# A change to a kernel

A Trainium2 kernel in raw Bass. Each change is traced through the code before it is run; then its result is given, and at the end why.

## The inputs

From the reference program:

~~~python
kernel_name = 'mk_decoder_postln_d1_seqx_r4_3a9f37'
~~~

The reference program's inputs, by name, type and shape:

~~~text
x: float32 [4, 512, 512]
ctx_2048: float32 [4, 512, 512]
L0_attn_Wq: float32 [512, 512]
L0_attn_Wkv_down: float32 [512, 128]
L0_attn_Wk_up: float32 [128, 512]
L0_attn_Wv_up: float32 [128, 512]
L0_xattn_W_qkv: float32 [1536, 512]
L0_xattn_W_o: float32 [512, 512]
L0_xattn_beta_q: float32 []
L0_xattn_beta_k: float32 []
L0_xattn_gate: float32 []
L0_xattn_log_tau: float32 []
L0_ffn_Wg: float32 [8, 512, 512]
L0_ffn_Wu: float32 [8, 512, 512]
L0_ffn_Wd: float32 [8, 512, 512]
L0_ffn_Ga: float32 [2, 512, 64]
L0_ffn_Gb: float32 [2, 64, 512]
L0_ffn_Ua: float32 [2, 512, 64]
L0_ffn_Ub: float32 [2, 64, 512]
L0_ffn_Da: float32 [2, 512, 64]
L0_ffn_Db: float32 [2, 64, 512]
L0_ffn_Wr: float32 [512, 8]
L0_ffn_temperature: float32 [1]
~~~

## The kernel

This version passes the check below. Parts that the changes do not touch are left out, as marked.

~~~python
import math
from contextlib import ExitStack
import numpy as np
import concourse.bass as bass
from concourse import mybir
from concourse.alu_op_type import AluOpType as ALU
ACT = mybir.ActivationFunctionType
AX = mybir.AxisListType.X
F32 = mybir.dt.float32
F16 = mybir.dt.float16
BF16 = mybir.dt.bfloat16
P = 128
B, S, D = 4, 512, 512
H, HD, NOPE = 16, 32, 8
ROPE = HD - NOPE
LAT = 128
E, F, R = 8, 512, 64
NL = 2
TOPK = 54
TT = S // P
DT = D // P
# ... lines 22 to 26 left out
SX = 16.0
SW = 64.0
SQ = 4.0
SV = 16.0
SP = 1024.0
SM = 16.0
SNM = 64.0
# ... lines 34 to 76 stand in the diff
    row.5 turn.4 fold.3 row.6 turn.5 fold.4 row.7 fold.5
# ... lines 78 to 90 stand in the diff
    return [u for u in seq if u[0] not in kinds]
A_FIN = [("res", t) for t in range(TT)] + [("ln", 0)]
# ... lines 93 to 121 left out
B_BANK = {"aT": (3, 0, 2, 3),
# ... lines 123 to 131 left out
B_NEXT = ("wo", "cT", "A", "CW", "xT", "sc")
def bank_before(bank, seq, n, earlier):
    at = lambda u: bank[u[0]][u[1]] if u[0] in bank else None
# ... lines 135 to 158 left out
PART = {1: "A", 5: "E", 6: "A", 2: "D", 7: "A", 3: "E", 4: "C"}
W_BLK = {1: 0, 2: 1, 4: 2, 5: 3, 6: 4, 7: 5, 3: 6}
X_BLK = {1: 0, 2: 1, 3: 3, 5: 4, 7: 5, 6: 6, 4: 7}
M_BLK = {1: 0, 2: 1, 4: 2, 5: 3, 6: 4, 7: 5, 3: 6}
# ... lines 163 to 171 left out
class Chain:
    def __init__(self, eng, sem, base=0):
        self.eng, self.sem, self.base, self.n = eng, sem, base, 0
    def link(self, ins, wait=None):
        self.n += 1
        ins.then_inc(self.sem, 1)
        (wait or self.eng.wait_ge)(self.sem, self.base + self.n)
    def step(self, ins):
        self.n += 1
        ins.then_inc(self.sem, 1)
    def passed(self, wait=None):
        (wait or self.eng.wait_ge)(self.sem, self.base + self.n)
def decoder(nc, a):
    ctx = ExitStack()
    def sem(name):
        return ctx.enter_context(nc.semaphore(name))
    def sb(stack, name, shape, dt=F32):
        return stack.enter_context(nc.sbuf_tensor(name, shape, dt))
    with ctx:
        banks = ctx.enter_context(nc.psum_tensor("banks", [P, 8, 512], F32))
# ... lines 192 to 208 left out
        sa = ctx.enter_context(ExitStack())
        x_in = sb(sa, "x_in", [P, TT, D])
        xT = sb(sa, "xT", [P, 2, DT, S], F16)
        cT = sb(sa, "cT", [P, 2, S], F16)
        wq = sb(sa, "wq", [P, 2, DT, D], F16)
        wkvd = sb(sa, "wkvd", [P, 2, DT, LAT], F16)
        wku = sb(sa, "wku", [P, 2, D], F16)
        wvu = sb(sa, "wvu", [P, 2, D], F16)
        rows = sb(sa, "rows", [P, 4, H, HD])
        turn_a = sb(sa, "turn_a", [P, H, ROPE // 2, 2])
        turn_b = sb(sa, "turn_b", [P, H, ROPE // 2, 2])
# ... lines 220 to 233 stand in the diff
        rsum = sb(sa, "rsum", [P, G, TT])
# ... lines 235 to 244 stand in the diff
        qflat = qcT[:, :, :].rearrange("p h s -> p (h s)")
        kflat = kcT[0:R, :, :].rearrange("p h s -> p (h s)")
        la_raw = qflat[:, 0:3072].bitcast(F32).rearrange("p (n t r) -> p n t r", n=6, t=4)
        laT = qflat[0:R, 3072:5120].rearrange("p (a h n) -> p a h n", a=2, h=2)
        lb_raw = kflat[:, 0:6144].bitcast(F32).rearrange("p (n d) -> p n d", n=6)
        lb16 = kflat[:, 6144:8192].rearrange("p (a h n) -> p a h n", a=2, h=2)
        sa.close()
# ... lines 252 to 288 left out
        w_fold = nc.dram_tensor("w_fold", (2, 3, D, F), F32, kind="Internal").ap()
        w_loaded = [sem(f"w_loaded{n}") for n in range(4)]
        cossin_loaded = sem("cossin_loaded")
        consts = sem("consts")
# ... lines 293 to 295 left out
        x_loaded = sem("x_loaded")
        res_loaded = sem("res_loaded")
# ... lines 298 to 303 stand in the diff
        cat_hi = sem("cat_hi")
        cat_lo = sem("cat_lo")
# ... lines 306 to 308 left out
        st_ready = sem("st_ready")
        exp_done = sem("exp_done")
        p_hi = sem("p_hi")
        p_lo_pool = sem("p_lo_pool")
        p_lo_dve = sem("p_lo_dve")
        norm_step = sem("norm_step")
        res_read = sem("res_read")
        comb_step = sem("comb_step")
# ... lines 317 to 339 left out
        b_ln = sem("b_ln")
        b_rstd = sem("b_rstd")
# ... lines 342 to 349 stand in the diff
        lora_lo = sem("lora_lo")
        lora_mm = sem("lora_mm")
# ... lines 352 to 381 left out
        def a_bank(u):
            return banks[:, A_BANK[u[0]][u[1]], :]
        def a_count(b, u):
# ... lines 385 to 390 stand in the diff
            return b * 4 + (u[1] + 1)
        def upto(b, u):
# ... lines 393 to 449 left out
        K3 = 3 * HD
        LORA = [("Ga", "Gb"), ("Ua", "Ub"), ("Da", "Db")]
        WN = ["Wg", "Wu", "Wd"]
        block = ctx.enter_context(nc.Block())
        @block.sync
        def _(sp):
            def load_x(dst, b, done):
                sp.dma_start(dst[:, :, :], a["x"][b].rearrange("(t p) d -> p t d", p=P)).then_inc(done, 16)
            load_x(x_in, 0, x_loaded)
            sp.dma_start(raw_wq, a["Wq"].rearrange("(t p) n -> p t n", p=P)).then_inc(w_loaded[0], 16)
            sp.dma_start(raw_kvd, a["Wkv"].rearrange("(t p) n -> p t n", p=P)).then_inc(w_loaded[1], 16)
            sp.dma_start(raw_ku, a["Wku"]).then_inc(w_loaded[2], 16)
            sp.dma_start(raw_vu, a["Wvu"]).then_inc(w_loaded[3], 16)
# ... lines 463 to 470 stand in the diff
            sp.dma_start(wr_raw[:, :, :], a["Wr"].rearrange("(t p) e -> p t e", p=P)).then_inc(s_loaded, 16)
            for n, name in enumerate(("gate", "beta_q", "beta_k", "log_tau")):
                sp.dma_start(coef[:, n:n + 1], a[name].partition_broadcast(P)).then_inc(s_loaded, 16)
            sp.dma_start(temp[:, 0:1], a["temperature"].partition_broadcast(P)).then_inc(s_loaded, 16)
            def move_values(b, half):
                heads = slice(half * 8, half * 8 + 8)
                sp.wait_ge(a_ready["pv"], a_upto(b - 1, ("pv", half * 8 + 7)))
                sp.dma_start(vcat[:, heads], vnext[:, heads]).then_inc(v_moved[half], 16)
            sp.wait_ge(a_ready["xT"], a_upto(0, ("xT", DT - 1)))
            load_x(x_in, 1, x_loaded)
            def store_fold(n):
                sp.wait_ge(lora_added, 4 * (n + 1))
                sp.dma_start(w_fold[n // 3, n % 3].rearrange("(t p) n -> p t n", p=P), w_raw[n])\
# ... lines 484 to 486 left out
            sp.wait_ge(a_drained["v"], a_upto(0, ("v", TT - 1)))
# ... lines 488 to 502 left out
            sp.wait_ge(a_drained["v"], a_upto(B - 1, ("v", TT - 1)))
            move_values(B - 1, 0)
            move_values(B - 1, 1)
            def load_x1(b):
# ... lines 507 to 513 stand in the diff
            load_context(0)
# ... lines 515 to 517 left out
            sp.wait_ge(st_ready, B * H + FREE)
# ... lines 519 to 526 left out
            def load_slice(q):
                e, m, f = SLICES[q]
                src = w_fold[e, m] if e < NL else a[WN[m]][e]
                if m < 2:
                    src = src.rearrange("(t p) (h i n) -> i p t h n", p=P, h=2, i=2)[f]
                    dst = stage[:, q % 2].rearrange("p (t h n) -> p t h n", t=4, h=2)
# ... lines 533 to 553 left out
        def _(pool):
            for s in [max_done, st_ready, exp_done, p_lo_pool, p_lo_dve, roped, cat_lo, nm_ready, v_moved[0], v_moved[1], comb_done, res_read,
                      att_ready, x2_kept] + \
                    [d[k] for d in (a_ready, a_drained) for k in A_PER] + [d[k] for d in (b_ready, b_drained) for k in B_BANK] + \
                    [b_low[k] for k in COPIED]:
                pool.sem_inc(s, FREE)
            for t in (identf, ident16, identb):
                pool.memset(t[:, :], 0.0).then_inc(consts, 1)
            pool.memset(mask_qk[:, :], 0.0).then_inc(consts, 1)
            pool.memset(mask_kq[:, :], 0.0).then_inc(consts, 1)
# ... lines 564 to 571 stand in the diff
            pool.affine_select(out=mask_qk[:, :], in_=mask_qk[:, :], compare_op=ALU.is_ge, fill=NEG, base=0,
                               pattern=[[-1, P]], channel_multiplier=1).then_inc(consts, 1)
# ... lines 574 to 580 stand in the diff
                               pattern=[[0, H // G], [-1, G], [0, S]], channel_multiplier=1).then_inc(own_rows, 1)
            pool.wait_ge(own_rows, 2)
            pool.wait_ge(cossin_loaded, 16)
            def heads(seq, b, nxt):
                for k, i in seq:
                    if k == "rope":
# ... lines 587 to 590 left out
                        for j, dst in ((0, turn_a), (1, turn_b)):
                            cs = cossin[:, j, t].unsqueeze(1).to_broadcast([P, H, ROPE // 2, 2])
                            nc.gpsimd.tensor_tensor(dst[:, :, :, :], pair, cs, ALU.mult).then_inc(roped, 1)
                        pool.wait_ge(roped, n * 4 + (2 + FREE))
                        half = NOPE + ROPE // 2
                        nc.gpsimd.tensor_tensor(rows[:, i % 4, :, NOPE:half], turn_a[:, :, :, 0], turn_a[:, :, :, 1],
                                                ALU.subtract).then_inc(roped, 1)
# ... lines 598 to 606 stand in the diff
            heads(own_part(A_POOL, A_NEXT), B - 1, None)
            def cross(seq, nxt):
                for k, t in seq:
                    dst = {"cT": cxT, "A": kq, "CW": cw}[k]
                    pool.wait_ge(b_hi[k], count(nxt, (k, t)))
                    nc.gpsimd.tensor_tensor(dst[:, 1, t, :], copyf[:, COPIED[k][t], :], dst[:, 0, t, :], ALU.subtract)\
# ... lines 613 to 696 left out
        def _(pe):
            def three(out, l, r, n, done=None):
                for i in range(n):
                    for j, (x, y) in enumerate(((0, 0), (0, 1), (1, 0))):
                        mm = nc.tensor.matmul(out, l(x, i), r(y, i), start=(i == 0 and j == 0),
                                              stop=(i == n - 1 and j == 2))
# ... lines 703 to 709 stand in the diff
                        continue
                    u = (k, i)
                    own = nxt if k in A_NEXT else b
                    if k in A_BANK:
                        bank, done = a_bank(u), a_ready[A_KIND.get(k, k)]
                        v, before = bank_before(A_BANK, seq, n, earlier)
                        if v is not None:
                            of = nxt if v[0] in A_NEXT else b
                            pe.wait_ge(a_drained[A_KIND.get(v[0], v[0])], a_upto(of - 1 if before else of, v))
                    if k == "xT":
                        if i == 0:
                            pe.wait_ge(x_loaded, own * 16 + 16)
                        for t in range(TT):
                            mm = nc.tensor.transpose(bank[:, t * P:(t + 1) * P], x_in[:, t, i * P:(i + 1) * P], identf[:, :])
# ... lines 724 to 728 left out
                    elif k == "row":
# ... lines 730 to 735 left out
                        else:
                            if i == 1:
                                pe.wait_ge(w_lo, 4)
                                pe.wait_ge(a_drained["c"], a_upto(own, ("c", 0)))
                            three(bank, lambda x, j: cT[:, x, ts], lambda y, j: wku[:, y, :], 1, done)
                    elif k == "v":
# ... lines 742 to 760 stand in the diff
                            nc.tensor.matmul(max_ps[:, o:o + w], qcT[0:K3, i, t * P:(t + 1) * P], kcT[0:K3, i, 0:w],
                                             start=True, stop=False)
                            mm = nc.tensor.matmul(max_ps[:, o + w - P:o + w], identb[:, :], mask_qk[:, :],
                                                  start=False, stop=True)
                        mm.then_inc(max_ready, 1)
                    elif k in ("mT", "mTn"):
                        pe.wait_ge(nm_ready, own * (H // G) + (i + 1 + FREE))
                        out = bank.bitcast(F16)
                        for t in range(TT):
                            mm = nc.tensor.transpose(out[:, t * P:(t + 1) * P], nm16[:, t, :], ident16[:, :])
                        mm.then_inc(done, 1)
                    elif k == "bk":
# ... lines 773 to 776 left out
                        pe.wait_ge(exp_done, own * H + (i + FREE))
                        for t in range(TT):
                            w = S - t * P
                            o = OFF[TT - t]
                            nc.tensor.matmul(st_ps[:, o:o + w], kcT[0:K3 + G, i, t * P:(t + 1) * P],
                                             qcT[0:K3 + G, i, t * P:S], start=True, stop=False)
# ... lines 783 to 802 stand in the diff
                    mm = nc.tensor.transpose(banks[0:R, 4 + n % 2, t * P:(t + 1) * P], la_raw[:, n, t, :], identf[:, :])
                mm.then_inc(la_turned, 1)
# ... lines 805 to 811 left out
            for u in A_START_PE:
                if u[0] == "turn":
                    turn_factor(u[1])
                elif u[0] == "fold":
                    low_rank(u[1])
# ... lines 817 to 826 stand in the diff
                heads(A_PE, b, b + 1, A_PE)
# ... lines 828 to 834 stand in the diff
                    u = (k, t)
                    own = nxt if k in B_NEXT else b
                    if k in B_BANK:
                        v, before = bank_before(B_BANK, seq, n, earlier)
                        if v is not None:
                            of = nxt if v[0] in B_NEXT else b
                            pe.wait_ge(b_drained[v[0]], upto(of - 1 if before else of, v))
                        bank = b_bank(u)
                    if k == "cT":
                        if t == 0:
                            pe.wait_ge(ctx_loaded, own * 16 + 16)
                        for i in range(4):
                            mm = nc.tensor.transpose(bank[:, i * P:(i + 1) * P], c_raw[:, i, t * P:(t + 1) * P], identf[:, :])
# ... lines 848 to 913 left out
            for r, (kind, n, f) in enumerate(C_ROUNDS):
                e, p = n // 2, n % 2
                for m, x in STEPS:
# ... lines 917 to 928 left out
                    if kind == "in":
# ... lines 930 to 933 left out
                        mm = product(banks[:, bank, :], lambda h, i: w16[x][:, f, h, W_BLK[m], i], lambda h, i: xc[:, p, h, X_BLK[m], i],
                                     2, first, True)
                    else:
# ... lines 937 to 940 left out
                        for t in range(2):
                            ts = slice((2 * x + t) * P, (2 * x + t + 1) * P)
                            mm = product(banks[:, bank, t * 256:(t + 1) * 256], lambda h, i: mid16[:, (2 * n + i) % 3, h, M_BLK[m], ts],
                                         lambda h, i: wd16[:, h, D_BLK[m], i], 2, first and t == 0, t == 1)
                    mm.then_inc(c_mm, 1)
        @block.scalar
# ... lines 947 to 953 stand in the diff
                    own = nxt if k in A_NEXT else b
                    was = None if b is None else b - 1
                    if k in ("xT", "c", "row", "v", "pv"):
                        act.wait_ge(a_ready[k], a_upto(own, u))
# ... lines 958 to 961 left out
                    elif k == "c":
                        act.wait_ge(a_ready["v"], a_upto(own - 1, ("v", TT - 1)))
                        scaled(cT[:, 0, :], a_bank(u), 1.0 / SW).then_inc(a_hi[k], 1)
                    elif k == "row":
                        act.wait_ge(cat_lo, own * (2 * TT) + (i - 3 + FREE))
                        scaled(rows[:, i % 4], a_bank(u).rearrange("p (h n) -> p h n", h=H), SQ / (SX * SW))\
                            .then_inc(a_drained[k], 1)
                    elif k == "v":
# ... lines 970 to 987 stand in the diff
                        g = own * H + i
                        act.wait_ge(exp_done, g + (1 + FREE))
                        act.wait_ge(a_ready["pv"], g + (FREE - 1))
                        scaled(phi[:, i % 2, :], pf[:, i % 2, :], 1.0).then_inc(p_hi, 1)
# ... lines 992 to 998 stand in the diff
                        nc.scalar.activation(lnv[:, 0:TT], mv[:, 0:TT, 1], ACT.Ln, bias=eps[:, 0:1]).then_inc(ln_done, 1)
                        act.wait_ge(ln_done, was + 1)
                        nc.scalar.activation(rstd[:, 0:TT], lnv[:, 0:TT], ACT.Exp, scale=-0.5).then_inc(rstd_ready, 1)
            heads(next_part(A_ACT, A_NEXT)[:DT], None, 0)
            for n, (w, raw) in enumerate(((wq, raw_wq), (wkvd, raw_kvd), (wku, raw_ku), (wvu, raw_vu))):
# ... lines 1004 to 1010 stand in the diff
                act.wait_ge(la_turned, n + 1)
                scaled(laT[:, n % 2, 0, :], banks[0:R, 4 + n % 2, :], SW).then_inc(lora_hi, 1)
            for u in A_START_ACT:
                if u[0] == "fold":
# ... lines 1015 to 1017 left out
                else:
                    heads([u], None, 0)
            heads(own_part(A_ACT, ("res", "ln")), 0, 1)
# ... lines 1021 to 1027 stand in the diff
            heads(last[at:], B - 1, None)
            act.wait_ge(s_loaded, 96)
            nc.scalar.activation(coef[:, 4:5], coef[:, 0:1], ACT.Exp, scale=-1.0).then_inc(coef_act, 1)
            nc.scalar.activation(coef[:, 5:6], coef[:, 3:4], ACT.Exp).then_inc(coef_act, 1)
            scaled(wr16[:, :, 0:E], wr_raw[:, :, :], SW).then_inc(wr_step, 1)
# ... lines 1033 to 1194 left out
        @block.vector
        def _(dve):
# ... lines 1197 to 1203 stand in the diff
            def refine(chain, n0, n1):
                y, t, v = rstd[:, n0:n1], nwt[:, n0:n1], mv[:, n0:n1, 1]
                chain.link(tt_(t, y, y, ALU.mult))
                chain.link(stt(out=t, in0=v, scalar=EPS, in1=t, op0=ALU.add, op1=ALU.mult))
                chain.link(ts_(t, t, -0.5, 1.5, ALU.mult, ALU.add))
                chain.link(tt_(y, y, t, ALU.mult))
            def heads(seq, b, nxt):
                for k, i in seq:
                    u = (k, i)
                    own = nxt if k in A_NEXT else b
                    if k in ("xT", "c", "v"):
                        dve.wait_ge(a_hi[k], a_count(own, u))
                        if k == "xT":
                            ins = low(xT[:, 1, i, :], a_bank(u), xT[:, 0, i, :], SX)
# ... lines 1218 to 1236 stand in the diff
                        g = own * H + i
                        if i % G == 0:
                            dve.wait_ge(nm_ready, own * (H // G) + (i // G + FREE))
# ... lines 1240 to 1244 left out
                        if i % G == G - 1:
                            dve.wait_ge(max_done, g * 4 + (4 + FREE))
                            dve.wait_ge(a_ready["mT"], own * (H // G) + (i // G + FREE))
                            ts_(nm16[:, :, K3:K3 + G], nmf[:, :, :], 1.0 / SNM, None, ALU.mult).then_inc(nm_ready, 1)
                    elif k in ("mT", "mTn"):
                        dve.wait_ge(a_ready["mT"], a_upto(own, u))
                        dve.wait_ge(st_ready, (own - 1) * H + (i * G + G + FREE))
                        src = a_bank(u).bitcast(F16)[K3:K3 + G, 0:S]
# ... lines 1253 to 1270 stand in the diff
                        dve.wait_ge(comb_done, b * (H // G) + FREE)
                        dve.wait_ge(res_loaded, was * 16 + 16)
                        row = resid[:, was * TT + i, :]
                        stt(out=row, in0=att[:, i, :], scalar=1.0 / SV, in1=x_res[:, i, :], op0=ALU.mult, op1=ALU.add)\
# ... lines 1275 to 1278 left out
                    elif k == "ln":
# ... lines 1280 to 1283 left out
                        for t in range(TT):
                            row = resid[:, was * TT + t, :]
# ... lines 1286 to 1547 left out
            for r, (kind, n, f) in enumerate(C_ROUNDS):
# ... lines 1549 to 1558 left out
                else:
                    add(r, n)
# ... lines 1561 to 1563 left out
            moments(2)
# ... lines 1565 to 1571 stand in the diff
COEF_STEPS = 7
# ... lines 1573 to 1602 left out
~~~

## The check

Each version is built for the chip and then run in the instruction-level simulator with its race detector on. The run must end, and the outputs must be finite and agree with the reference within bounds. A version can fail by a data race, a semaphore race, a deadlock, NaN or inf, wrong values, a read of memory that it has not written, or a refusal by the build. The simulator fills memory that was never written with NaN and refuses most reads of bytes that still belong to an earlier tile. The race detector takes semaphore waits and drains, with what follows from them, as order. Queue order serves between TensorE's matmuls and transposes, except in the row-tile case below; on another engine it does not order a compute instruction's write after an earlier compute instruction's read, whatever the distance. It also counts as data races, when nothing orders them, two engines on one PSUM bank and 32-partition quadrant, reads included; two matmuls from different row tiles of one tiling mode into one bank and quadrant; and two Pool instructions in which different Q7 cores both read or both write the same 16 partitions, the cores being counted from each operand's start partition. A wait on an engine's compute instruction covers its earlier compute instructions. Most reads of SBUF or PSUM bytes last written under another tensor's name are refused, padding included.

## Change 1, to the kernel above

~~~diff
--- before.py
+++ after.py
@@ -34,43 +34,45 @@
 G = 4
 TRI = sum((i + 1) * P for i in range(TT))
 OFF = {4: 0, 3: 512, 1: 896, 2: 1024}
-A_NEXT = ("xT", "c", "row", "rope", "rhi", "rlo", "v", "cat0", "bqn", "maxn", "mTn")
+A_NEXT = ("xT", "c", "row", "rope", "rhi", "rlo", "v", "q0", "k0", "bqn", "maxn", "mTn")
 A_KIND = {"mTn": "mT"}
-A_PER = {"xT": DT, "c": 1, "row": 2 * TT, "v": TT, "cat0": 2 * TT, "cat1": 2 * TT, "mT": H // G, "pv": H}
+A_PER = {"xT": DT, "c": 1, "row": 2 * TT, "v": TT, "q0": TT, "k0": TT, "q1": TT, "k1": TT, "mT": H // G, "pv": H}
 A_BANK = {"xT": (6, 7, 6, 7),
-          "cat1": (6, 7, 6, 7, 7, 7, 6, 6),
+          "q1": (6, 6, 7, 6),
+          "k1": (7, 7, 7, 6),
           "row": (6, 7, 7, 7, 6, 7, 6, 7),
           "c": (6,),
           "pv": (7, 7, 7, 7, 6, 6, 7, 6, 6, 6, 7, 7, 7, 7, 7, 7),
           "mT": (None, 6, 7, 7),
           "v": (6, 6, 6, 6),
-          "cat0": (6, 7, 6, 6, 7, 7, 7, 6),
+          "q0": (6, 6, 7, 7),
+          "k0": (7, 6, 7, 6),
           "mTn": (6,)}
 def steps(text):
     return [(k, int(i)) for k, i in (word.split(".") for word in text.split())]
 A_PE = steps("""
-    xT.0 xT.1 bk.0 bq.5 cat1.0 cat1.1 xT.2 xT.3 bk.1 cat1.2 bq.6 cat1.3 row.0 cat1.4 bk.2 cat1.5 c.0 pv.0 bq.7
-    cat1.6 row.1 bk.3 cat1.7 row.2 mT.1 bq.8 pv.1 v.0 row.3 bk.4 bq.9 pv.2 row.4 bq.10 v.1 pv.3 bq.11 bk.5 v.2
-    row.5 bq.12 row.6 bk.6 mT.2 pv.4 bq.13 row.7 bk.7 cat0.0 bq.14 cat0.1 pv.5 bk.8 cat0.2 pv.6 cat0.3 bk.9
-    cat0.4 bq.15 pv.7 cat0.5 bk.10 pv.8 cat0.6 cat0.7 bk.11 mT.3 pv.9 bqn.0 bk.12 pv.10 bqn.1 bk.13 pv.11 bk.14
+    xT.0 xT.1 bk.0 bq.5 q1.0 k1.0 xT.2 xT.3 bk.1 q1.1 bq.6 k1.1 row.0 q1.2 bk.2 k1.2 c.0 pv.0 bq.7
+    q1.3 row.1 bk.3 k1.3 row.2 mT.1 bq.8 pv.1 v.0 row.3 bk.4 bq.9 pv.2 row.4 bq.10 v.1 pv.3 bq.11 bk.5 v.2
+    row.5 bq.12 row.6 bk.6 mT.2 pv.4 bq.13 row.7 bk.7 q0.0 bq.14 k0.0 pv.5 bk.8 q0.1 pv.6 k0.1 bk.9
+    q0.2 bq.15 pv.7 k0.2 bk.10 pv.8 q0.3 k0.3 bk.11 mT.3 pv.9 bqn.0 bk.12 pv.10 bqn.1 bk.13 pv.11 bk.14
     pv.12 bqn.2 bk.15 pv.13 bqn.3 v.3 pv.14 mTn.0 bqn.4 pv.15
 """)
 A_ACT = steps("""
-    xT.0 xT.1 exp.0 xT.2 xT.3 exp.1 hi.0 hi.1 row.0 exp.2 c.0 pv.0 hi.2 row.1 rhi.0 exp.3 row.2 rhi.1 pv.1 hi.3
+    xT.0 xT.1 exp.0 k1.0 xT.2 xT.3 exp.1 hi.0 k1.1 hi.1 row.0 k1.2 exp.2 c.0 pv.0 hi.2 row.1 k1.3 rhi.0 exp.3 row.2 rhi.1 pv.1
     row.3 v.0 exp.4 rhi.2 hi.4 pv.2 row.4 rhi.3 v.1 ln.0 pv.3 v.2 row.5 exp.5 rhi.4 hi.5 row.6 rhi.5 exp.6 pv.4
-    hi.6 row.7 exp.7 rhi.6 pv.5 hi.7 exp.8 pv.6 hi.8 rhi.7 exp.9 pv.7 hi.9 exp.10 pv.8 hi.10 exp.11 hi.11 pv.9
-    exp.12 pv.10 hi.12 exp.13 pv.11 hi.13 exp.14 pv.12 hi.14 exp.15 pv.13 hi.15 v.3 pv.14 pv.15
+    hi.6 row.7 exp.7 rhi.6 k0.0 pv.5 exp.8 pv.6 k0.1 hi.8 rhi.7 exp.9 pv.7 k0.2 hi.9 exp.10 pv.8 hi.10 k0.3 exp.11 pv.9
+    exp.12 pv.10 hi.12 exp.13 pv.11 hi.13 exp.14 pv.12 hi.14 exp.15 pv.13 v.3 pv.14 pv.15
 """)
 A_DVE = steps("""
-    xT.0 xT.1 cat1.0 cat1.1 max.5 xT.2 xT.3 cat1.2 res.0 cat1.3 lo.0 cat1.4 max.6 cat1.5 res.1 c.0 lo.1 cat1.6
-    max.7 cat1.7 res.2 mT.1 rlo.0 lo.2 max.8 lo.3 rlo.1 v.0 max.9 rlo.2 res.3 max.10 v.1 lo.4 rlo.3 max.11 v.2
-    ln.0 max.12 rlo.4 mT.2 lo.5 max.13 lo.6 cat0.0 rlo.5 cat0.1 max.14 cat0.2 lo.7 comb.0 cat0.3 cat0.4 max.15
-    lo.8 rlo.6 cat0.5 rlo.7 lo.9 cat0.6 cat0.7 lo.10 mT.3 maxn.0 lo.11 comb.1 lo.12 maxn.1 comb.2 lo.13 maxn.2
-    lo.14 maxn.3 v.3 lo.15 mTn.0 maxn.4 comb.3
+    xT.0 xT.1 q1.0 max.5 xT.2 xT.3 q1.1 res.0 lo.0 q1.2 max.6 res.1 c.0 q1.3
+    max.7 res.2 mT.1 rlo.0 max.8 rlo.1 v.0 max.9 rlo.2 res.3 max.10 v.1 lo.4 rlo.3 max.11 v.2
+    ln.0 max.12 rlo.4 mT.2 max.13 lo.6 q0.0 rlo.5 max.14 q0.1 comb.0 q0.2 max.15
+    lo.8 rlo.6 rlo.7 q0.3 mT.3 maxn.0 comb.1 lo.12 maxn.1 comb.2 maxn.2
+    lo.14 maxn.3 v.3 mTn.0 maxn.4 comb.3
 """)
 A_POOL = steps("""
-    lo.0 rope.0 lo.1 rope.1 lo.2 rope.2 rope.3 lo.3 rope.4 lo.4 rope.5 lo.5 rope.6 lo.6 rope.7 lo.7 lo.8 lo.9
-    lo.10 lo.11 lo.12 lo.13 lo.14 lo.15
+    rope.0 lo.1 rope.1 lo.2 rope.2 rope.3 rope.4 rope.5 lo.5 rope.6 rope.7 lo.9
+    lo.10 lo.13
 """)
 A_START_PE = steps("""
     xT.0 xT.1 xT.2 xT.3 turn.0 turn.1 row.0 c.0 row.1 fold.0 row.2 v.0 row.3 turn.2 fold.1 row.4 v.1 turn.3 fold.2 v.2
@@ -78,13 +80,16 @@
 """)
 A_START_ACT = steps("""
     fold.0 fold.1 row.0 c.0 row.1 rhi.0 row.2 rhi.1 row.3 v.0 fold.2 rhi.2 row.4 rhi.3 v.1 fold.3 v.2 row.5 rhi.4 fold.4
-    row.6 rhi.5 fold.5 row.7 rhi.6 rhi.7 v.3
+    row.6 rhi.5 fold.5 row.7 rhi.6 rhi.7 k0.0 k0.1 k0.2 k0.3 v.3
 """)
 A_START_DVE = steps("""
     half.0 half.1 c.0 rlo.0 rlo.1 fold.0 v.0 rlo.2 half.2 fold.1 v.1 rlo.3 half.3 fold.2 v.2 rlo.4 half.4 fold.3 rlo.5
-    half.5 fold.4 fold.5 cat0.0 cat0.1 cat0.2 cat0.3 cat0.4 rlo.6 cat0.5 rlo.7 cat0.6 cat0.7 maxn.0 maxn.1 maxn.2
+    half.5 fold.4 fold.5 q0.0 q0.1 q0.2 rlo.6 rlo.7 q0.3 maxn.0 maxn.1 maxn.2
     maxn.3 v.3 mTn.0 maxn.4
 """)
+LOW_DVE = (0, 4, 6, 8, 12, 14)
+LOW_POOL = (1, 2, 5, 9, 10, 13)
+HALVED = sorted(LOW_DVE + LOW_POOL)
 def next_part(seq, kinds):
     return [u for u in seq if u[0] in kinds]
 def own_part(seq, kinds):
@@ -220,14 +225,18 @@
         cossin = sb(sa, "cossin", [P, 2, TT, ROPE // 2, 2])
         cat = sb(sa, "cat", [P, 2 * TT, H, 3, HD], F16)
         vnext = sb(sa, "vnext", [P, H, TT, 66], F16)
+        vnext_halved = vnext[:, :, :, :].rearrange("p (g j) t n -> p g j t n", j=G)[:, :, 0:G - 1]
+        vnext_whole = vnext[:, :, :, :].rearrange("p h t n -> p (h t n)").bitcast(F32).rearrange("p (g j t n) -> p g j t n", j=G, t=TT, n=HD + 1)[:, :, G - 1]
         nm16 = sb(sa, "nm16", [P, TT, P], F16)
         qcT = sb(sa, "qcT", [P, H, S], F16)
         kcT = sb(sa, "kcT", [P, H, S], F16)
         vcat = sb(sa, "vcat", [P, H, TT, 66], F16)
+        vcat_whole = vcat[:, :, :, :].rearrange("p h t n -> p (h t n)").bitcast(F32).rearrange("p (h t n) -> p h t n", h=H, t=TT)
         pf = sb(sa, "pf", [P, 2, TRI])
         phi = sb(sa, "phi", [P, 2, TRI], F16)
         plo = sb(sa, "plo", [P, 2, TRI], F16)
-        osb = sb(sa, "osb", [P, 2, G, TT, 65])
+        osb = sb(sa, "osb", [P, 2, G, TT, HD + 1])
+        raw_small = sb(sa, "raw_small", [P, 1024])
         nmf = sb(sa, "nmf", [P, TT, G])
         mask_qk = sb(sa, "mask_qk", [P, P], BF16)
         mask_kq = sb(sa, "mask_kq", [P, P], BF16)
@@ -235,10 +244,9 @@
         x_res = sb(sa, "x_res", [P, TT, D])
         att = sb(sa, "att", [P, TT, D])
         raw_wq = pf[:, :, :].rearrange("p a n -> p (a n)")[:, 0:DT * D].rearrange("p (t n) -> p t n", t=DT)
-        raw_osb = osb[:, :, :, :, :].rearrange("p a h t n -> p (a h t n)")
-        raw_kvd = raw_osb[:, 0:DT * LAT].rearrange("p (t n) -> p t n", t=DT)
-        raw_ku = raw_osb[:, 512:1024]
-        raw_vu = raw_osb[:, 1024:1536]
+        raw_kvd = osb[:, :, :, :, :].rearrange("p a h t n -> p (a h t n)")[:, 0:DT * LAT].rearrange("p (t n) -> p t n", t=DT)
+        raw_ku = raw_small[:, 0:512]
+        raw_vu = raw_small[:, 512:1024]
         w_top = sb(sa, "w_top", [P, 3, 4, 512])
         w_cat = vcat[:, :, :, :].rearrange("p h t n -> p (h t n)").bitcast(F32)[:, 0:2048].rearrange("p (t n) -> p t n", t=4)
         w_raw = [w_cat, w_top[:, 0], w_top[:, 1], w_top[:, 2], x_res[:, :, :], att[:, :, :]]
@@ -298,6 +306,7 @@
         a_ready = {k: sem(f"a_{k}_ready") for k in A_PER}
         a_hi = {k: sem(f"a_{k}_hi") for k in ("xT", "c", "v")}
         a_drained = {k: sem(f"a_{k}_drained") for k in A_PER}
+        v_whole = sem("v_whole")
         v_moved = [sem(f"v_moved{k}") for k in range(2)]
         comb_done = sem("comb_done")
         roped = sem("roped")
@@ -342,8 +351,7 @@
         x2_written = sem("x2_written")
         x1_fetched = sem("x1_fetched")
         x2_kept = sem("x2_kept")
-        la_loaded = [sem(f"la{n}_loaded") for n in range(6)]
-        lb_loaded = [sem(f"lb{n}_loaded") for n in range(6)]
+        factors_loaded = [sem(f"factors{n}_loaded") for n in range(6)]
         wf_loaded = [sem(f"wf{n}_loaded") for n in range(6)]
         la_turned = sem("la_turned")
         lora_hi = sem("lora_hi")
@@ -385,6 +393,11 @@
             return b * A_PER[A_KIND.get(u[0], u[0])] + (u[1] + 1)
         def a_upto(b, u):
             return b * A_PER[A_KIND.get(u[0], u[0])] + (u[1] + 1 + FREE)
+        def wait_low(eng, b, i):
+            if i in LOW_DVE:
+                eng.wait_ge(p_lo_dve, b * len(LOW_DVE) + (LOW_DVE.index(i) + 1 + FREE))
+            elif i in LOW_POOL:
+                eng.wait_ge(p_lo_pool, b * len(LOW_POOL) + (LOW_POOL.index(i) + 1 + FREE))
         def b_bank(u):
             return banks[:, B_BANK[u[0]][u[1]], :]
         def count(b, u):
@@ -463,8 +476,8 @@
             sp.dma_start(cossin[:, :, :, :, :], a["cossin"]).then_inc(cossin_loaded, 16)
             for n in range(6):
                 la, lb = (a[name][n // 3] for name in LORA[n % 3])
-                sp.dma_start(la_raw[:, n], la.rearrange("(t p) r -> p t r", p=P)).then_inc(la_loaded[n], 16)
-                sp.dma_start(lb_raw[:, n], lb).then_inc(lb_loaded[n], 16)
+                sp.dma_start(la_raw[:, n], la.rearrange("(t p) r -> p t r", p=P)).then_inc(factors_loaded[n], 16)
+                sp.dma_start(lb_raw[:, n], lb).then_inc(factors_loaded[n], 16)
                 if n % 2:
                     for k in (n - 1, n):
                         sp.dma_start(w_raw[k], a[WN[k % 3]][k // 3].rearrange("(t p) n -> p t n", p=P)).then_inc(wf_loaded[k], 16)
@@ -507,7 +520,8 @@
                 sp.dma_start(x1row[:, :, :], resid[:, bass.ds(b * TT, TT), :]).then_inc(x1_fetched, 16)
             def load_context(b):
                 sp.dma_start(c_raw[:, :, :], a["ctx"][b].rearrange("(t p) d -> p t d", p=P)).then_inc(ctx_loaded, 16)
-            sp.wait_ge(a_ready["cat1"], a_upto(B - 1, ("cat1", 2 * TT - 1)))
+            for k in ("q1", "k1"):
+                sp.wait_ge(a_ready[k], a_upto(B - 1, (k, TT - 1)))
             for half in range(2):
                 sp.wait_ge(v_moved[half], B * 16 + FREE)
             sp.dma_start(raw_q[:, :, :], a["W_qkv"][0:D].rearrange("(t p) n -> p t n", p=P)).then_inc(bq_loaded, 16)
@@ -564,8 +578,9 @@
             pool.memset(eps[:, :], EPS).then_inc(consts, 1)
             pool.memset(negc[:, :], -GOLDEN_CENTER).then_inc(consts, 1)
             pool.memset(nm16[:, :, :], 0.0).then_inc(consts, 1)
-            pool.memset(vnext[:, :, :, 64:66], 1.0).then_inc(consts, 1)
-            pool.wait_ge(consts, 9)
+            pool.memset(vnext_halved[:, :, :, :, HD:HD + 1], 1.0).then_inc(consts, 1)
+            pool.memset(vnext_whole[:, :, :, HD:HD + 1], 1.0).then_inc(consts, 1)
+            pool.wait_ge(consts, 10)
             for t in (identf, ident16, identb):
                 pool.affine_select(out=t[:, :], in_=t[:, :], compare_op=ALU.not_equal, fill=1.0, base=0,
                                    pattern=[[-1, P]], channel_multiplier=1).then_inc(consts, 1)
@@ -574,7 +589,7 @@
             pool.affine_select(out=mask_kq[:, :], in_=mask_kq[:, :], compare_op=ALU.is_ge, fill=NEG, base=0,
                                pattern=[[1, P]], channel_multiplier=-1).then_inc(consts, 1)
             own_row = kcT[K3:K3 + G, :, :].rearrange("p (g j) n -> p g j n", j=G)
-            pool.wait_ge(consts, 14)
+            pool.wait_ge(consts, 15)
             pool.memset(kcT[K3:K3 + G, :, :], 0.0).then_inc(own_rows, 1)
             pool.wait_ge(own_rows, 1)
             pool.affine_select(out=own_row, in_=own_row, compare_op=ALU.not_equal, fill=SNM, base=0,
@@ -598,9 +613,8 @@
                         nc.gpsimd.tensor_tensor(rows[:, i % 4, :, half:HD], turn_b[:, :, :, 1], turn_b[:, :, :, 0],
                                                 ALU.add).then_inc(roped, 1)
                     elif k == "lo":
-                        pool.wait_ge(p_hi, b * H + (i + 1))
-                        nc.gpsimd.tensor_tensor(plo[:, i % 2, 0:POOL_COLS], pf[:, i % 2, 0:POOL_COLS],
-                                                phi[:, i % 2, 0:POOL_COLS], ALU.subtract).then_inc(p_lo_pool, 1)
+                        pool.wait_ge(p_hi, b * len(HALVED) + (HALVED.index(i) + 1))
+                        nc.gpsimd.tensor_tensor(plo[:, i % 2, :], pf[:, i % 2, :], phi[:, i % 2, :], ALU.subtract).then_inc(p_lo_pool, 1)
             heads(next_part(A_POOL, A_NEXT), None, 0)
             with pool.Fori(0, B - 1) as b:
                 heads(A_POOL, b, b + 1)
@@ -703,7 +717,7 @@
                 if done is not None:
                     mm.then_inc(done, 1)
                 return mm
-            pe.wait_ge(consts, 14)
+            pe.wait_ge(consts, 15)
             def heads(seq, b, nxt, earlier, first=0, end=None):
                 for n, (k, i) in enumerate(seq[:end]):
                     if n < first:
@@ -742,19 +756,22 @@
                         if i == 0:
                             pe.wait_ge(a_drained["c"], a_upto(own, ("c", 0)))
                         three(bank, lambda x, j: cT[:, x, i * P:(i + 1) * P], lambda y, j: wvu[:, y, :], 1, done)
-                    elif k in ("cat0", "cat1"):
-                        pe.wait_ge(cat_lo, own * (2 * TT) + (i + 1 + FREE))
+                    elif k in ("q0", "k0", "q1", "k1"):
+                        row = 2 * i + (k[0] == "k")
+                        pe.wait_ge(cat_lo, own * (2 * TT) + (row + 1 + FREE))
                         out = bank.bitcast(F16)
                         for j in range(8):
-                            src = cat[:, i, (k == "cat1") * 8 + j].rearrange("p a n -> p (a n)")
+                            src = cat[:, row, (k[1] == "1") * 8 + j].rearrange("p a n -> p (a n)")
                             mm = nc.tensor.transpose(out[0:K3, j * P:(j + 1) * P], src, ident16[:, :])
                         mm.then_inc(done, 1)
                     elif k in ("bq", "bqn"):
                         pe.wait_ge(max_done, (own * H + i) * 4 + FREE)
                         if k == "bqn" and i == 0:
-                            pe.wait_ge(a_drained["cat0"], a_upto(own, ("cat0", 2 * TT - 1)))
+                            for name in ("q0", "k0"):
+                                pe.wait_ge(a_drained[name], a_upto(own, (name, TT - 1)))
                         if k == "bq" and i == 8:
-                            pe.wait_ge(a_drained["cat1"], a_upto(own, ("cat1", 2 * TT - 1)))
+                            for name in ("q1", "k1"):
+                                pe.wait_ge(a_drained[name], a_upto(own, (name, TT - 1)))
                         for t in range(TT):
                             w = (t + 1) * P
                             o = OFF[t + 1]
@@ -783,20 +800,25 @@
                             mm = nc.tensor.matmul(st_ps[:, o:o + P], identb[:, :], mask_kq[:, :], start=False, stop=True)
                         mm.then_inc(st_ready, 1)
                     elif k == "pv":
-                        pe.wait_ge(p_lo_pool, own * H + (i + 1 + FREE))
-                        pe.wait_ge(p_lo_dve, own * H + (i + 1 + FREE))
+                        wait_low(pe, own, i)
+                        if i not in HALVED:
+                            pe.wait_ge(exp_done, own * H + (i + 1 + FREE))
                         if i % 8 == 0:
                             pe.wait_ge(v_moved[i // 8], own * 16 + (16 + FREE))
                         for q in range(TT):
-                            out = bank[:, q * 65:(q + 1) * 65]
+                            out = bank[:, q * (HD + 1):(q + 1) * (HD + 1)]
                             for t in range(q + 1):
                                 o = OFF[TT - t] + (q - t) * P
-                                for x, w in enumerate((phi, plo)):
-                                    mm = nc.tensor.matmul(out, w[:, i % 2, o:o + P], vcat[:, i, t, 0:65],
-                                                          start=(t == 0 and x == 0), stop=(t == q and x == 1))
+                                if i not in HALVED:
+                                    mm = nc.tensor.matmul(out, pf[:, i % 2, o:o + P], vcat_whole[:, i, t, :], start=t == 0, stop=t == q)
+                                    continue
+                                high, low = vcat[:, i, t, 0:HD + 1], vcat[:, i, t, HD + 2:2 * HD + 2]
+                                nc.tensor.matmul(out, phi[:, i % 2, o:o + P], high, start=t == 0, stop=False)
+                                nc.tensor.matmul(out[:, 0:HD], phi[:, i % 2, o:o + P], low, start=False, stop=False)
+                                mm = nc.tensor.matmul(out, plo[:, i % 2, o:o + P], high, start=False, stop=t == q)
                         mm.then_inc(done, 1)
             def turn_factor(n):
-                pe.wait_ge(la_loaded[n], 16)
+                pe.wait_ge(factors_loaded[n], 32)
                 if n >= 2:
                     pe.wait_ge(lora_lo, 2 * (n - 1))
                 for t in range(4):
@@ -817,10 +839,10 @@
                 else:
                     at = next_part(A_PE, A_NEXT).index(u)
                     heads(next_part(A_PE, A_NEXT), None, 0, [], at, at + 1)
-            at = next_part(A_PE, A_NEXT).index(("cat0", 0))
+            at = next_part(A_PE, A_NEXT).index(("q0", 0))
             pe.wait_ge(lora_added, 24)
             heads(next_part(A_PE, A_NEXT), None, 0, [], at)
-            for k in ("xT", "c", "row", "v", "cat0"):
+            for k in ("xT", "c", "row", "v", "q0", "k0"):
                 pe.wait_ge(a_drained[k], a_upto(0, (k, A_PER[k] - 1)))
             pe.wait_ge(a_drained["mT"], a_upto(0, ("mT", 0)))
             with pe.Fori(0, B - 1) as b:
@@ -828,7 +850,7 @@
             heads(own_part(A_PE, A_NEXT), B - 1, B, A_PE)
             pe.wait_ge(max_done, B * H * 4 + FREE)
             pe.wait_ge(exp_done, B * H + FREE)
-            for k in ("cat1", "mT", "pv"):
+            for k in ("q1", "k1", "mT", "pv"):
                 pe.wait_ge(a_drained[k], a_upto(B - 1, (k, A_PER[k] - 1)))
             def cross(seq, b, nxt, earlier):
                 for n, (k, t) in enumerate(seq):
@@ -947,7 +969,7 @@
         def _(act):
             def scaled(out, in_, scale):
                 return nc.scalar.activation(out, in_, ACT.Copy, scale=scale)
-            act.wait_ge(consts, 14)
+            act.wait_ge(consts, 15)
             def heads(seq, b, nxt):
                 for k, i in seq:
                     u = (k, i)
@@ -970,18 +992,29 @@
                         if i == 0:
                             act.wait_ge(v_moved[0], own * 16 + FREE)
                             act.wait_ge(v_moved[1], own * 16 + FREE)
-                        scaled(vnext[:, :, i, 0:HD], a_bank(u).rearrange("p (h n) -> p h n", h=H), SV / (SX * SW))\
-                            .then_inc(a_hi[k], 1)
+                        src = a_bank(u).rearrange("p (g j n) -> p g j n", j=G, n=HD)
+                        scaled(vnext_whole[:, :, i, 0:HD], src[:, :, G - 1], SV / (SX * SW)).then_inc(v_whole, 1)
+                        scaled(vnext_halved[:, :, :, i, 0:HD], src[:, :, 0:G - 1], SV / (SX * SW)).then_inc(a_hi[k], 1)
+                    elif k in ("k0", "k1"):
+                        act.wait_ge(a_ready[k], a_upto(own, u))
+                        half = int(k[1])
+                        if i == 0:
+                            act.wait_ge(st_ready, (own - 1) * H + (8 * half + 8 + FREE))
+                        scaled(kcT[0:K3, half * 8:half * 8 + 8, i * P:(i + 1) * P],
+                               a_bank(u).bitcast(F16)[0:K3, :].rearrange("p (h n) -> p h n", h=8), 1.0).then_inc(a_drained[k], 1)
                     elif k == "rhi":
                         act.wait_ge(roped, own * (8 * TT) + (4 * (i + 1) + FREE))
-                        act.wait_ge(a_ready["cat1"], a_upto(own - 1, ("cat1", i)))
+                        act.wait_ge(a_ready["qk"[i % 2] + "1"], a_upto(own - 1, ("qk"[i % 2] + "1", i // 2)))
                         dst = cat[:, i, :, 0:2] if i % 2 == 0 else cat[:, i, :, 0:3:2]
                         scaled(dst, rows[:, i % 4].unsqueeze(2).to_broadcast([P, H, 2, HD]), 1.0).then_inc(cat_hi, 1)
                     elif k == "exp":
                         g = own * H + i
                         act.wait_ge(st_ready, g + (1 + FREE))
-                        act.wait_ge(p_lo_pool, g + (FREE - 1))
-                        act.wait_ge(p_lo_dve, g + (FREE - 1))
+                        of, before = (own, i - 2) if i >= 2 else (own - 1, i + H - 2)
+                        if before in HALVED:
+                            wait_low(act, of, before)
+                        else:
+                            act.wait_ge(a_ready["pv"], a_upto(of, ("pv", before)))
                         nc.scalar.activation(pf[:, i % 2, :], st_ps[:, 0:TRI], ACT.Exp,
                                              scale=1.0 / (SQ * SQ * math.sqrt(HD))).then_inc(exp_done, 1)
                     elif k == "hi":
@@ -992,7 +1025,7 @@
                     elif k == "pv":
                         if i % G == 0:
                             act.wait_ge(comb_done, own * (H // G) + (i // G - 1 + FREE))
-                        scaled(osb[:, i // G % 2, i % G], a_bank(u)[:, 0:TT * 65].rearrange("p (t n) -> p t n", t=TT), 1.0)\
+                        scaled(osb[:, i // G % 2, i % G], a_bank(u)[:, 0:TT * (HD + 1)].rearrange("p (t n) -> p t n", t=TT), 1.0)\
                             .then_inc(a_drained[k], 1)
                     elif k == "ln":
                         act.wait_ge(var_ready, was * TT + TT)
@@ -1004,7 +1037,7 @@
                 act.wait_ge(w_loaded[n], 16)
                 scaled(w[:, 0], raw, SW).then_inc(w_hi, 1)
             def factor_halves(n):
-                act.wait_ge(lb_loaded[n], 16)
+                act.wait_ge(factors_loaded[n], 32)
                 if n >= 2:
                     act.wait_ge(lora_mm, 4 * (n - 1))
                 scaled(lb16[:, n % 2, 0, :], lb_raw[:, n], SW).then_inc(lora_hi, 1)
@@ -1021,7 +1054,7 @@
             with act.Fori(1, B - 1) as b:
                 heads(A_ACT, b, b + 1)
             last = own_part(A_ACT, A_NEXT)
-            at = last.index(("hi", 13))
+            at = last.index(("hi", 14))
             heads(last[:at], B - 1, None)
             act.wait_ge(bq_loaded, 16)
             scaled(wqw[:, 0], raw_q[:, :, :], SW).then_inc(bw_hi, 1)
@@ -1197,7 +1230,7 @@
             ts_, tt_, stt = nc.vector.tensor_scalar, nc.vector.tensor_tensor, nc.vector.scalar_tensor_tensor
             def low(out, src, hi, scale):
                 return stt(out=out, in0=src, scalar=scale, in1=hi, op0=ALU.mult, op1=ALU.subtract)
-            dve.wait_ge(consts, 14)
+            dve.wait_ge(consts, 15)
             def wait_apart(signal, value):
                 dve.wait_ge(signal, value)
                 dve.sem_inc(passed, 1)
@@ -1218,19 +1251,20 @@
                         elif k == "c":
                             ins = low(cT[:, 1, :], a_bank(u), cT[:, 0, :], 1.0 / SW)
                         else:
-                            ins = low(vnext[:, :, i, HD:2 * HD], a_bank(u).rearrange("p (h n) -> p h n", h=H),
-                                      vnext[:, :, i, 0:HD], SV / (SX * SW))
+                            dve.wait_ge(v_whole, a_count(own, u))
+                            ins = low(vnext_halved[:, :, :, i, HD + 2:2 * HD + 2], a_bank(u).rearrange("p (g j n) -> p g j n", j=G, n=HD)[:, :, 0:G - 1],
+                                      vnext_halved[:, :, :, i, 0:HD], SV / (SX * SW))
                         ins.then_inc(a_drained[k], 1)
                     elif k == "rlo":
                         dve.wait_ge(cat_hi, own * (2 * TT) + (i + 1))
                         dst = cat[:, i, :, 2] if i % 2 == 0 else cat[:, i, :, 1]
                         tt_(dst, rows[:, i % 4], cat[:, i, :, 0], ALU.subtract).then_inc(cat_lo, 1)
-                    elif k in ("cat0", "cat1"):
-                        half = int(k == "cat1")
+                    elif k in ("q0", "q1"):
+                        half = int(k[1])
                         dve.wait_ge(a_ready[k], a_upto(own, u))
                         if i == 0:
                             dve.wait_ge(st_ready, (own - 1) * H + (8 * half + 8 + FREE))
-                        nc.vector.tensor_copy((qcT, kcT)[i % 2][0:K3, half * 8:half * 8 + 8, i // 2 * P:(i // 2 + 1) * P],
+                        nc.vector.tensor_copy(qcT[0:K3, half * 8:half * 8 + 8, i * P:(i + 1) * P],
                                               a_bank(u).bitcast(F16)[0:K3, :].rearrange("p (h n) -> p h n", h=8))\
                             .then_inc(a_drained[k], 1)
                     elif k in ("max", "maxn"):
@@ -1253,18 +1287,16 @@
                         nc.vector.tensor_copy(qcT[K3:K3 + G, i * G:(i + 1) * G, :], src.unsqueeze(1).to_broadcast([G, G, S]))\
                             .then_inc(a_drained["mT"], 1)
                     elif k == "lo":
-                        dve.wait_ge(p_hi, own * H + (i + 1))
-                        tt_(plo[:, i % 2, POOL_COLS:TRI], pf[:, i % 2, POOL_COLS:TRI], phi[:, i % 2, POOL_COLS:TRI],
-                            ALU.subtract).then_inc(p_lo_dve, 1)
+                        dve.wait_ge(p_hi, own * len(HALVED) + (HALVED.index(i) + 1))
+                        tt_(plo[:, i % 2, :], pf[:, i % 2, :], phi[:, i % 2, :], ALU.subtract).then_inc(p_lo_dve, 1)
                     elif k == "comb":
-                        chain = Chain(dve, comb_step, own * (2 * H // G) + 2 * i)
+                        chain = Chain(dve, comb_step, own * (H // G) + i)
                         dve.wait_ge(comb_done, own * (H // G) + (i + FREE))
                         dve.wait_ge(a_drained["pv"], a_upto(own, ("pv", i * G + G - 1)))
                         src = osb[:, i % 2]
                         o4 = att[:, :, i * P:(i + 1) * P].rearrange("p t (h n) -> p h t n", h=G)
-                        chain.link(nc.vector.reciprocal(rsum[:, :, :], src[:, :, :, 64]))
-                        chain.link(tt_(o4, src[:, :, :, 0:HD], src[:, :, :, HD:2 * HD], ALU.add))
-                        tt_(o4, o4, rsum[:, :, :].unsqueeze(3).to_broadcast([P, G, TT, HD]), ALU.mult).then_inc(comb_done, 1)
+                        chain.link(nc.vector.reciprocal(rsum[:, :, :], src[:, :, :, HD]))
+                        tt_(o4, src[:, :, :, 0:HD], rsum[:, :, :].unsqueeze(3).to_broadcast([P, G, TT, HD]), ALU.mult).then_inc(comb_done, 1)
                     elif k == "res":
                         was = b - 1
                         chain = Chain(dve, norm_step, was * A_NORM + i)
@@ -1565,7 +1597,6 @@
             moments(3)
             final_norm(1)
 FREE = 16
-POOL_COLS = 896
 A_NORM = TT + 4
 TOP_STEPS = 1 + 2 * ((TOPK - 1) // 8)
 B_STEPS = 3 * TT + 4
~~~

### Trace

1. The hunks, in order.
 - Tables: `cat0`/`cat1` become `q0,k0,q1,k1` with four units each; their PSUM banks are 6 and 7. The step lists are rewritten. `LOW_DVE`, `LOW_POOL` and `HALVED` (12 heads) are new.
 - Buffers: views `vnext_halved`, `vnext_whole` and `vcat_whole` are added; `osb` goes from 65 to 33 columns; `raw_small` is added; `raw_ku` and `raw_vu` move into it.
 - Semaphores: `v_whole` is added, `factors_loaded` replaces two lists, and `wait_low` is added.
 - SP: factor loads share a semaphore; the wait before `raw_q` is split in two.
 - Pool: two memsets on `vnext` replace one; `consts` goes 9→10 and 14→15; `lo` covers the whole row.
 - PE: transposes, `pv` and drain waits change.
 - ACT: `v` is split, `k0/k1` are added, and `exp` waits differently.
 - DVE: `v` lows, `q0/q1`, `lo` and `comb` change.

2. Banks. The old `cat1` list (6,7,6,7,7,7,6,6) at even positions gives 6,6,7,6 = `q1`, and at odd positions 7,7,7,6 = `k1`. `cat0` gives 6,6,7,7 and 7,6,7,6, equal to `q0` and `k0`. The order on PE is unchanged, so the bank sequence is the same. Drain counts are now 4 per batch per name, matching `A_PER`. The Pool list that adds `FREE` iterates over `A_PER`, so the new names receive their 16.

3. Space. The old `osb` is 2·4·4·65 = 2080 floats. The new one is 1056 floats, plus `raw_small` 1024, which is again 2080. `raw_kvd` needs 512 of 1056. Neutral.

4. `consts`. Three identities, two masks, `eps`, `negc` and `nm16` make 8; two memsets make 10; five selects make 15. The waits of 10 and 15 agree.

5. `p_hi` counts. `A_ACT` holds hi 0,1,2,4,5,6,8,9,10,12,13,14, twelve in order, which is `HALVED`. Pool takes 1,2,5,9,10,13 and DVE 0,4,6,8,12,14, each in its index order. For head 14 of batch 0 the DVE waits for `p_hi` 12. Good.

6. Can `exp` overwrite `pf` too early? For i=0 in batch 0, `before` is 14 in batch -1: -6+6+16 = 16, met by the initial value. For i=1, `before` is 15: -16+16+16 = 16. For i=5, `before` is 3, not halved, so `a_ready["pv"]` after pv.3 is awaited; that matmul reads `pf`. For i=6, `before` is 4; the DVE subtraction follows hi.4, so both readers of `pf` are done. `phi` and `plo`: hi.i waits for pv through i-2, and lo.i waits for hi.i. Closed.

7. Deadlock, early in the body. ACT runs exp.0 k1.0 xT.2; PE runs bk.0 bq.5 q1.0 k1.0 xT.2. k1.0 is in bank 7 after xT.1, drained by DVE before q1.0. PE's xT.2 waits for q1.0, which DVE drains before its own xT.2. Next, k1.2 follows bk.2, which needs exp.1, earlier on ACT. k1.3 needs bk.3 and so exp.2, also earlier.
 Middle: pv.8 needs lo.8, behind max.15 on DVE, which needs bq.15, earlier on PE. exp.9 needs pv.7; its bank 6 needs k0.1 drained, earlier on ACT. q0.3 needs rlo.6 after lo.8, which needs hi.8, and k0.3 needs rlo.7 after rhi.7; both precede k0.3 on ACT.
 End: exp.13 needs pv.11, which needs pv.10 drained from bank 7, earlier on ACT. No cycle appears in the printed lists.

8. `kcT` now written by ACT. k0.0 waits `st_ready` for bk.7 of the current batch, and bq.0..7 precede it on PE. `bqn.0` waits for both `q0` and `k0` drained, and `bq.8` for `q1` and `k1`. During startup PE waits `lora_added` 24 before q0.0, and k0.0 waits for PE, so the factors that share `kcT` are finished.

9. `pv` arithmetic. Halved heads use columns 0:33 as high values with the one, and 34:66 as low values. `phi*high`, `phi*low` into 32 columns and `plo*high` accumulate under one start per q; a later q starts after the former group ends. Whole heads multiply fp32 `pf` by 33 fp32 words, the last being one. `comb` divides by column 32. The chain base `own*4+i` fits one link each.

10. Operand shapes. The low `stt` now has free dims g, j, n (4, 3, 32) with steps 1056, 264, 1, which cannot merge. The Trainium skill gives three 3-D patterns for the two-tensor layout without an immediate, and does not say the limit for the one with an immediate. This is an open risk of a build refusal. The 5-D memset view has a last size of 1, and j and t merge, leaving two steps.

11. Who writes every byte that is read? SP issues `sp.dma_start(vcat[:, heads], vnext[:, heads])`, all 66 halves per head and token. For head 0, token 0, `scaled(vnext_halved[:, :, :, i, 0:HD]` writes 0..31. The memset `vnext_halved[:, :, :, :, HD:HD+1]` writes 32. `vnext_halved[:, :, :, i, HD + 2:2 * HD + 2]` writes 34..65. Column 33 has no writer. For head 3, `vnext_whole` writes 32 floats and a one, so all 66 halves are covered.

12. Is column 33 filled elsewhere? The former `vnext[:, :, :, 64:66]` memset wrote both trailing columns; the new one writes a single column. `w_cat` lies in `vcat`, the destination, not in `vnext`. No other printed line writes `vnext` before the first move. So the first `move_values` reads 12 heads × 4 tokens of unwritten halves on each partition. The matmuls skip column 33 (slices 0:33 and 34:66), so no NaN would reach an output; the read itself is the fault, on every schedule.

13. `factors_loaded` gathers two DMAs and is awaited at 32, the full total, so neither can be short. `v_whole` is awaited at b·4+i+1 before the DVE drains `v`, so the SP move also follows the whole part.

14. Weighing. The synchronisation and arithmetic hold. The unwritten column 33 is read by the first value move on every schedule, and the check forbids a read of unwritten memory. The three-dim `stt` could be refused earlier, but nothing states that limit. The forecast is a read of never-written memory; a pass remains possible if the simulator lets a copy carry unused bytes.

Verdict before the run: it reads memory that it has not written, or goes out of bounds (chance of passing: 30 in 100).

### Result

The version was refused by the build.

~~~text
AssertionError: scalar_tensor_tensor: in1 lowers to [[4224, 128], [1056, 4], [264, 3], [1, 32]], which has 3 free dimensions of more than one element; the compiler back end takes at most two besides the partition dimension (contiguous dimensions merge: slice or rearrange the operand so that they do, or issue one scalar_tensor_tensor per outer index) (the compiler back end: "ScalarTensorTensor instruction requires 2D or 3D inputs")
  line 1228, in decoder: @block.vector
  line 1345, in _: heads([u], None, 0)
  line 1255, in heads: ins = low(vnext_halved[:, :, :, i, HD + 2:2 * HD + 2], a_bank(u).rearrange("p (g j n) -> p g j n", j=G, n=HD)[:, :, 0:G - 1],
  line 1232, in low: return stt(out=out, in0=src, scalar=scale, in1=hi, op0=ALU.mult, op1=ALU.subtract)
~~~

## Trying a fix

Step 10 named this refusal: `in1` keeps g, j, n as [1056, 4], [264, 3], [1, 32], three free dimensions against two allowed; one `low` per j supplies two. Step 12's unwritten column 33, still hidden, needs a writer before `move_values`; both are mended.

~~~diff
--- before.py
+++ after.py
@@ -579,5 +579,5 @@
             pool.memset(negc[:, :], -GOLDEN_CENTER).then_inc(consts, 1)
             pool.memset(nm16[:, :, :], 0.0).then_inc(consts, 1)
-            pool.memset(vnext_halved[:, :, :, :, HD:HD + 1], 1.0).then_inc(consts, 1)
+            pool.memset(vnext[:, :, :, HD:HD + 2], 1.0).then_inc(consts, 1)
             pool.memset(vnext_whole[:, :, :, HD:HD + 1], 1.0).then_inc(consts, 1)
             pool.wait_ge(consts, 10)
@@ -1253,6 +1253,8 @@
                         else:
                             dve.wait_ge(v_whole, a_count(own, u))
-                            ins = low(vnext_halved[:, :, :, i, HD + 2:2 * HD + 2], a_bank(u).rearrange("p (g j n) -> p g j n", j=G, n=HD)[:, :, 0:G - 1],
-                                      vnext_halved[:, :, :, i, 0:HD], SV / (SX * SW))
+                            src = a_bank(u).rearrange("p (g j n) -> p g j n", j=G, n=HD)
+                            for j in range(G - 1):
+                                ins = low(vnext_halved[:, :, j, i, HD + 2:2 * HD + 2], src[:, :, j],
+                                          vnext_halved[:, :, j, i, 0:HD], SV / (SX * SW))
                         ins.then_inc(a_drained[k], 1)
                     elif k == "rlo":
~~~

Each `low` now has free dimensions g and n, and the increment on the third covers the earlier two, so drain counts stay. The `vnext` memset writes columns 32 and 33 of every head with `consts` still 10 and 15; in whole heads ACT overwrites that word after waiting for 15. The remaining risk is a fault elsewhere in the large rewrite, such as a shape limit or an order in the step lists. The traced order favours a pass. Chance of passing: 72 in 100.

The patched version produced NaN or inf.

~~~text
NonfiniteError: vnext has 1021 nan elements, 0.37767814867424243%
~~~

### A second try, on top of the first

The run shows that the refusal is gone and that another fault, which it hid, now shows. The message counts 1021 NaN elements in `vnext`, 0.37768%, so 270336 elements were read: 128 partitions × 8 heads × 4 tokens × 66 halves, the source `vnext[:, heads]` of one value move. Heads 3, 7, 11 and 15 now hold fp32 words, yet this DMA reads them as F16. The low half of such a word is arbitrary mantissa bits; 2046 of 65536 patterns are fp16 NaN. Two whole heads give 128·2·4·32 = 32768 low halves, so about 1023 are expected. The change set this off by storing fp32 through `vnext_whole`. The repair here moves the same bytes as F32. Halved heads stay safe: an fp32 NaN or inf needs a high half that is itself an fp16 NaN.

~~~diff
--- before.py
+++ after.py
@@ -489,5 +489,6 @@
                 heads = slice(half * 8, half * 8 + 8)
                 sp.wait_ge(a_ready["pv"], a_upto(b - 1, ("pv", half * 8 + 7)))
-                sp.dma_start(vcat[:, heads], vnext[:, heads]).then_inc(v_moved[half], 16)
+                vnext_words = vnext[:, :, :, :].rearrange("p h t n -> p (h t n)").bitcast(F32).rearrange("p (h t n) -> p h t n", h=H, t=TT)
+                sp.dma_start(vcat_whole[:, heads], vnext_words[:, heads]).then_inc(v_moved[half], 16)
             sp.wait_ge(a_ready["xT"], a_upto(0, ("xT", DT - 1)))
             load_x(x_in, 1, x_loaded)
~~~

Source and destination both cover 8 heads × 4 tokens × 33 words, the same bytes as before, with no cast and the same increment of 16. Columns 32 and 33 are both 1.0 in halved heads, so their shared word is finite too. PE reads halved heads as fp16 only in halved slices and whole heads as fp32. What remains is a later fault not yet reached: a race, a value bound or a deadlock in the new step lists. Chance of passing: 80 in 100.

The patched version passed the check.

The pass confirms that two-dimensional `low` calls build and that the F32 move clears the NaN report. The patch cures the build refusal and gives `vnext` column 33 a writer, which no run tested alone. The F32 views move the same bytes as before, so that part only quiets the check. It gives up the single low subtraction per `v` unit: DVE now issues three. No other printed line reads whole heads as F16. The patched version was not run on a chip.

## Why change 1 failed

The rule comes from the build message: a `scalar_tensor_tensor` operand may keep at most two free dimensions of more than one element after merging. The original kernel met it by indexing all 16 heads as one dimension.

The second run showed another rule: the check refuses NaN by the dtype under which bytes are read, a plain move included. Before the change all of `vnext` was F16 data, so an F16 move saw finite numbers. The change stored fp32 words in every fourth head and left the move's view as it was.

On a chip. The build refuses this version, so no program exists and nothing reaches a chip.

The trace in hindsight. Step 10 reached the real operand, with the right steps and "which cannot merge", but left it as "an open risk", and step 14 ranked it second. A refusal at build precedes any simulated read, so the shape had to be weighed first. The printed code showed a warning: the passing call used one head dimension and the change added a third free dimension.

Steps 11 and 12 named a second fault: column 33 of the halved heads had no printed writer. No run tested it alone, since the first try gave it one with `HD:HD + 2`.

Step 12 also miscounted. `move_values` takes eight heads at a time, six of them halved, so the first move reads 6·4 = 24 such halves per partition; 12·4 = 48 is both moves together.

Step 11 called the whole heads covered because every byte had a writer. It did not ask under which dtype the move reads them, and that was the fault that the second run showed.

To carry over. When a change takes a subset of heads through a grouped view, lower each `scalar_tensor_tensor` operand to step and count pairs and check that at most two free dimensions of more than one element remain after merging. Weigh such a build limit ahead of any fault that only a run can show. When a buffer starts to hold two dtypes, check every reader's view of it, the plain DMA moves included.
